# A change to a kernel

A Trainium2 kernel in Tile for eight cores. Each change is traced through the code before it is run; then its result is given, and at the end why.

## The inputs

From the reference program:

~~~python
kernel_name = 'mk_seq_postln_d1_jaxref_r4_e1f632'
~~~

The reference program's inputs, by name, type and shape, before any split over the cores:

~~~text
L0_attn_X: bfloat16 [8, 1024, 256]
L0_attn_W_Q: bfloat16 [256, 256]
L0_attn_W_K: bfloat16 [256, 256]
L0_attn_W_V: bfloat16 [256, 256]
L0_ffn_w_gate: bfloat16 [704, 256]
L0_ffn_w_up: bfloat16 [704, 256]
L0_ffn_w_down: bfloat16 [256, 704]
~~~

## The kernel

This version passes the check below.

~~~python
import math
import numpy as np
import concourse.bass as bass
from concourse import mybir
from concourse.libnrt import get_dma_mask_from_physical, logical_to_physical_core_id
A = mybir.AluOpType
F = mybir.ActivationFunctionType
X = mybir.AxisListType.X
BF = mybir.dt.bfloat16
F16 = mybir.dt.float16
F32 = mybir.dt.float32
U16 = mybir.dt.uint16
P = 128
L = 1024
H = 256
I = 704
NT = L // P
NB_X = H // 16
NB_H = I // 16
WCOLS = 544
def input_shard_spec():
    return {"L0_attn_X": (("core_a", "core_b", "hbm"), None, None)}
def _tables():
    import ml_dtypes
    bf = ml_dtypes.bfloat16
    half = H // 2
    scale_vec = (np.arange(0, H, 2, dtype=np.float32) + 0.4 * H) / (1.4 * H)
    power = np.arange(L, dtype=np.float32) / 512.0
    scale = scale_vec[:, None].astype(np.float64) ** power[None, :]
    inv_freq = (1.0 / 10000.0 ** (np.arange(half, dtype=np.float32) / half)).astype(np.float32)
    ang = (np.arange(L, dtype=np.float32)[None, :] * inv_freq[:, None]).astype(np.float32).astype(np.float64)
    s, c = np.sin(ang), np.cos(ang)
    rope = np.stack([c * scale, s * scale, c / scale, s / scale], axis=1)
    p = np.arange(P)[:, None]
    x = np.arange(15 * P)[None, :]
    d = np.abs(p - x + 7 * P)
    decay = 0.9 ** d.astype(np.float64)
    decay[decay < 1.2e-38] = 0.0
    return rope.astype(bf), decay.astype(bf), np.eye(P).astype(bf)
def kernel(tc, ins, outs):
    nc = tc.nc
    V, S, G, T = nc.vector, nc.scalar, nc.gpsimd, nc.tensor
    out = outs[0]
    groups = [list(range(8))]
    rope_np, decay_np, eye_np = _tables()
    rope_d = nc.inline_tensor(rope_np, name="rope_tab")
    decay_d = nc.inline_tensor(decay_np, name="decay_tab")
    eye_d = nc.inline_tensor(eye_np, name="eye_tab")
    from contextlib import ExitStack
    with ExitStack() as es:
        con = es.enter_context(tc.sbuf_pool(name="con", bufs=1))
        wk = es.enter_context(tc.sbuf_pool(name="wk", bufs=3))
        y4 = es.enter_context(tc.sbuf_pool(name="y4", bufs=4))
        sm = es.enter_context(tc.sbuf_pool(name="sm", bufs=5))
        pS = es.enter_context(tc.psum_pool(name="pS", bufs=2))
        pT = es.enter_context(tc.psum_pool(name="pT", bufs=2))
        pO = es.enter_context(tc.psum_pool(name="pO", bufs=2))
        es.enter_context(tc.manual_schedule())
        ident = con.tile([P, P], BF, name="ident")
        x_sb = con.tile([P, NT, H], BF, name="x_sb")
        wqkv = con.tile([P, 3, 2, H], BF, name="wqkv")
        rope = con.tile([P, 4, L], BF, name="rope")
        decay = con.tile([P, 15 * P], BF, name="decay")
        wgu = con.tile([88, 2, H], BF, name="wgu")
        wd = con.tile([32, I], BF, name="wd")
        mhalf = con.tile([P, 1], F32, name="mhalf")
        wmine = con.tile([P, WCOLS], BF, name="wmine")
        wall = con.tile([P, 8, WCOLS], BF, name="wall")
        hqs = [con.tile([P, 6, P], BF, name="hq%d" % k) for k in range(3)]
        evs = [con.tile([P, 8, H], BF, name="ev%d" % i) for i in range(NT)]
        xin = ins["L0_attn_X"]
        wsrc = [ins[k][:, :].rearrange("(c p) f -> p c f", p=P) for k in ("L0_attn_W_Q", "L0_attn_W_K", "L0_attn_W_V")]
        S.dma_start(out=ident[:], in_=eye_d[:, :])
        for t in range(0, NT, 4):
            nc.sync.dma_start(out=x_sb[:, t:t + 4, :], in_=xin[0, t * P:(t + 4) * P, :].rearrange("(t p) f -> p t f", p=P))
        nc.sync.dma_start(out=wqkv[:, 1], in_=wsrc[1])
        nc.sync.dma_start(out=rope[:, 2:4], in_=rope_d[:, 2:4, :])
        nc.sync.dma_start(out=wqkv[:, 0], in_=wsrc[0])
        nc.sync.dma_start(out=rope[:, 0:2], in_=rope_d[:, 0:2, :])
        nc.sync.dma_start(out=wqkv[:, 2], in_=wsrc[2])
        nc.sync.dma_start(out=decay[:], in_=decay_d[:, :])
        pid = G.partition_id()
        for n, k in enumerate(("L0_ffn_w_gate", "L0_ffn_w_up")):
            src = ins[k][:, :].rearrange("(b j) f -> j b f", j=16)
            G.dma_start(out=wgu[:, n, :], in_=src[bass.ds(pid * 2, 2)])
        src = ins["L0_ffn_w_down"][:, :].rearrange("(b j) f -> j b f", j=16)
        G.dma_start(out=wd[:], in_=src[bass.ds(pid * 2, 2)])
        warm = con.tile([P, 512], BF, name="warm")
        V.memset(warm[:], 0.0)
        G.memset(mhalf[:], -0.5)
        eps = con.tile([P, 1], F32, name="eps")
        G.memset(eps[:], 1e-5)
        G.memset(wmine[:, 352:], 0.0)
        G.memset(wmine[64:, :352], 0.0)
        for k in range(3):
            G.memset(hqs[k][:, 5, 64:], 0.0)
        def scales(m, n, np_, tag):
            sp = sm.tile([np_, n], BF, name="sp_" + tag)
            iv = sm.tile([np_, n], BF, name="iv_" + tag)
            V.tensor_scalar(sp[:], m, 16384.0 / 6.0, 16384.0e-12, A.mult, A.max)
            with nc.allow_low_precision(reason="block scale kept in bf16"):
                V.reciprocal(iv[:], sp[:])
            return sp, iv
        MAGIC = 1.5 * 2.0 ** 32
        def rnd(q):
            u = q.bitcast(U16)
            V.tensor_scalar(u, u, MAGIC, MAGIC, A.add, A.subtract)
        xT = con.tile([P, 2, L], BF, name="xT")
        wps0 = pS.tile([P, L], F32, name="S")
        for k in range(6):
            T.matmul(wps0[:, :512], lhsT=warm[:, :P], rhs=warm[:], start=True, stop=True)
        for h in range(4):
            ps = pO.tile([P, 2, 2, P], BF, name="O") if h % 2 else pT.tile([P, 2, 2, P], BF, name="T")
            for t in range(2):
                for c in range(2):
                    T.transpose(ps[:, c, t], x_sb[:, h * 2 + t, c * P:(c + 1) * P], ident[:])
            (V.tensor_copy if h % 2 else S.copy)(xT[:, :, h * 256:(h + 1) * 256].rearrange("p c (t q) -> p c t q", t=2), ps[:])
        raw, rot, tt = {}, {}, {}
        for nm in "qk":
            raw[nm] = con.tile([P, 2, L], BF, name=nm + "raw")
            rot[nm] = con.tile([P, 2, L], BF, name=nm + "rot")
            tt[nm] = [con.tile([P, 2, L], BF, name=nm + "t%d" % k) for k in range(2)]
        for n, nm in ((1, "k"), (0, "q")):
            for h in range(2):
                ps = pS.tile([P, 2, 512], F32, name="S")
                for eo in range(2):
                    for c in range(2):
                        T.matmul(ps[:, eo], lhsT=wqkv[:, n, c, eo::2], rhs=xT[:, c, h * 512:(h + 1) * 512],
                                 start=c == 0, stop=c == 1)
                S.copy(raw[nm][:, :, h * 512:(h + 1) * 512], ps[:])
        v_sb = con.tile([P, NT, H], BF, name="v_sb")
        for h in range(2):
            ps = pS.tile([P, 4, H], F32, name="S")
            for t in range(4):
                for c in range(2):
                    T.matmul(ps[:, t], lhsT=xT[:, c, (h * 4 + t) * P:(h * 4 + t + 1) * P], rhs=wqkv[:, 2, c],
                             start=c == 0, stop=c == 1)
            S.copy(v_sb[:, h * 4:(h + 1) * 4], ps[:])
        wm = sm.tile([88, 2 * NB_X], F32, name="wm")
        dm = sm.tile([32, NB_H], F32, name="dm")
        wq16 = con.tile([88, 2, H], F16, name="wq16")
        wqb = con.tile([88, 2, H], BF, name="wqb")
        wd16 = con.tile([32, I], F16, name="wd16")
        wdb = con.tile([32, I], BF, name="wdb")
        D = {}
        def gq1():
            V.tensor_reduce(wm[:], wgu[:].rearrange("p g (b j) -> p (g b) j", j=16), X, A.max, apply_absolute_value=True)
        def gq2():
            D["w"] = scales(wm[:], 2 * NB_X, 88, "w")
        def gq3():
            for g in range(2):
                V.tensor_tensor(wq16[:, g].rearrange("p (j b) -> p j b", j=16),
                                wgu[:, g].rearrange("p (b j) -> p j b", j=16),
                                D["w"][1][:, g * 16:(g + 1) * 16].unsqueeze(1).broadcast_to([88, 16, 16]), A.mult)
        def gq4():
            rnd(wq16[:].rearrange("p g f -> p (g f)"))
            for g in range(2):
                G.tensor_tensor(wqb[:, g].rearrange("p (j b) -> p j b", j=16),
                                wq16[:, g].rearrange("p (j b) -> p j b", j=16),
                                D["w"][0][:, g * 16:(g + 1) * 16].unsqueeze(1).broadcast_to([88, 16, 16]), A.mult)
        def dq1():
            V.tensor_reduce(dm[:], wd[:].rearrange("p (b j) -> p b j", j=16), X, A.max, apply_absolute_value=True)
        def dq2():
            D["s"] = scales(dm[:], NB_H, 32, "d")
        def dq3():
            div = D["s"][1]
            V.tensor_tensor(wd16[:].rearrange("p (j b) -> p j b", j=16), wd[:].rearrange("p (b j) -> p j b", j=16),
                            div[:].unsqueeze(1).broadcast_to([32, 16, NB_H]), A.mult)
        def dq4():
            rnd(wd16[:])
            dsp = D["s"][0]
            G.tensor_tensor(wdb[:].rearrange("p (j b) -> p j b", j=16), wd16[:].rearrange("p (j b) -> p j b", j=16),
                            dsp[:].unsqueeze(1).broadcast_to([32, 16, NB_H]), A.mult)
        def rope_part(E, nm, n, lo, hi):
            w = hi - lo
            co = rope[:, 2 * n, lo:hi].unsqueeze(1).broadcast_to([P, 2, w])
            si = rope[:, 2 * n + 1, lo:hi].unsqueeze(1).broadcast_to([P, 2, w])
            rw, t0, t1 = raw[nm][:, :, lo:hi], tt[nm][0], tt[nm][1]
            E.tensor_tensor(t0[:, :, lo:hi], rw, co, A.mult)
            E.tensor_tensor(t1[:, :, lo:hi], rw, si, A.mult)
            E.tensor_tensor(rot[nm][:, 0, lo:hi], t0[:, 0, lo:hi], t1[:, 1, lo:hi], A.subtract)
            E.tensor_tensor(rot[nm][:, 1, lo:hi], t0[:, 1, lo:hi], t1[:, 0, lo:hi], A.add)
        def rope_ops(nm, n, lo, hi):
            w = hi - lo
            co = rope[:, 2 * n, lo:hi].unsqueeze(1).broadcast_to([P, 2, w])
            si = rope[:, 2 * n + 1, lo:hi].unsqueeze(1).broadcast_to([P, 2, w])
            rw, t0, t1 = raw[nm][:, :, lo:hi], tt[nm][0], tt[nm][1]
            return [lambda E: E.tensor_tensor(t0[:, :, lo:hi], rw, co, A.mult),
                    lambda E: E.tensor_tensor(t1[:, :, lo:hi], rw, si, A.mult),
                    lambda E: E.tensor_tensor(rot[nm][:, 0, lo:hi], t0[:, 0, lo:hi], t1[:, 1, lo:hi], A.subtract),
                    lambda E: E.tensor_tensor(rot[nm][:, 1, lo:hi], t0[:, 1, lo:hi], t1[:, 0, lo:hi], A.add)]
        k0, k1, q0 = rope_ops("k", 1, 0, 512), rope_ops("k", 1, 512, L), rope_ops("q", 0, 0, 256)
        k0[0](V)
        k0[1](V)
        k1[1](G)
        k0[2](V)
        k0[3](V)
        k1[0](V)
        q0[0](V)
        q0[1](V)
        k1[2](V)
        k1[3](V)
        q0[2](V)
        q0[3](V)
        rope_part(V, "q", 0, 256, 512)
        rope_part(G, "q", 0, 512, L)
        qr, kr = rot["q"], rot["k"]
        def weights_out():
            wps = pT.tile([P, 1024], BF, name="T")
            for g in range(2):
                for c in range(2):
                    o = (g * 2 + c) * 88
                    T.transpose(wps[:, o:o + 88], wqb[:, g, c * P:(c + 1) * P], ident[:88, :88])
            for c in range(6):
                n = min(P, I - c * P)
                T.transpose(wps[:n, 352 + c * 32:384 + c * 32], wdb[:, c * P:c * P + n], ident[:32, :32])
            S.copy(wmine[:, :512], wps[:, :512])
            S.copy(wmine[:64, 512:], wps[:64, 512:544])
            with tc.collective(replica_groups=groups, shared_outs=[wall[:]], sems=1) as cc:
                inc = cc.remote_dma_broadcast_einops(wall[:], wmine[:], remote_sem=cc.sems[0], repeat="R p f -> S p R f")
                cc.wait_inc(cc.sems[0], inc, acquire=[wall[:]])
        x1 = con.tile([P, NT, H], BF, name="x1")
        x1qT = con.tile([P, NT, 2, P], BF, name="x1qT")
        R = [dict() for _ in range(NT)]
        def a_S(i):
            sps = R[i]["s"] = pS.tile([P, L], F32, name="S")
            for h in range(2):
                for c in range(2):
                    T.matmul(sps[:, h * 512:(h + 1) * 512], lhsT=qr[:, c, i * P:(i + 1) * P],
                             rhs=kr[:, c, h * 512:(h + 1) * 512], start=c == 0, stop=c == 1)
        def a_max(i):
            nm = R[i]["nm"] = sm.tile([P, 1], F32, name="nm")
            V.tensor_reduce(nm[:], R[i]["s"][:], X, A.max, negate=True)
        def a_exp(i):
            pr = R[i]["pr"] = wk.tile([P, L], BF, name="pr")
            ls = R[i]["ls"] = sm.tile([P, 1], F32, name="ls")
            S.activation(pr[:], R[i]["s"][:], F.Exp, bias=R[i]["nm"][:], accum_out=ls[:])
        def a_T(i):
            tp = R[i]["tp"] = pT.tile([P, 1024], BF, name="T")
            for j in range(NT):
                T.transpose(tp[:, j * P:(j + 1) * P], R[i]["pr"][:, j * P:(j + 1) * P], ident[:])
        def a_decay(i):
            pt = R[i]["pt"] = wk.tile([P, L], BF, name="pt")
            V.tensor_tensor(pt[:], R[i]["tp"][:], decay[:, (7 - i) * P:(15 - i) * P], A.mult)
            ri = R[i]["ri"] = sm.tile([P, 1], F32, name="ri")
            V.reciprocal(ri[:], R[i]["ls"][:])
        def a_PV(i):
            op = R[i]["op"] = pO.tile([P, H], F32, name="O")
            pt = R[i]["pt"]
            for j in range(NT):
                T.matmul(op[:], lhsT=pt[:, j * P:(j + 1) * P], rhs=v_sb[:, j], start=j == 0, stop=j == NT - 1)
        def a_y(i):
            y = R[i]["y"] = y4.tile([P, H], BF, name="y")
            R[i]["ys"] = sm.tile([P, 1], F32, name="ys")
            V.scalar_tensor_tensor(y[:], R[i]["op"][:], R[i]["ri"][:], x_sb[:, i], A.mult, A.add,
                                   accum_out=R[i]["ys"][:])
        def st_bn(i, src):
            st = R[i]["st"] = sm.tile([P, 6], F32, name="st")
            V.bn_stats(st[:], src)
        def st_ag(i):
            mv = R[i]["mv"] = sm.tile([P, 2], F32, name="mv")
            V.bn_aggr(mv[:], R[i]["st"][:])
        def st_pow(i):
            mv = R[i]["mv"]
            ve = sm.tile([P, 1], F32, name="ve")
            rs = R[i]["rs"] = sm.tile([P, 1], F32, name="rs")
            G.tensor_scalar(ve[:], mv[:, 1:2], 1e-5, None, A.add)
            G.tensor_tensor(rs[:], ve[:], mhalf[:], A.pow)
            b = R[i]["nb"] = sm.tile([P, 1], F32, name="nb")
            G.tensor_scalar(b[:], mv[:, 0:1], -1.0, rs[:], A.mult, A.mult)
        def a_nm(i):
            b = R[i]["nmean"] = sm.tile([P, 1], F32, name="nmean")
            G.tensor_scalar(b[:], R[i]["ys"][:], -1.0 / H, None, A.mult)
        def a_sq(i):
            R[i]["ssq"] = sm.tile([P, 1], F32, name="ssq")
            sqj = wk.tile([P, H], BF, name="sqj")
            S.activation(sqj[:], R[i]["y"][:], F.Square, bias=R[i]["nmean"][:], accum_out=R[i]["ssq"][:])
        def a_pow(i):
            ve = sm.tile([P, 1], F32, name="ve")
            rs = R[i]["rs"] = sm.tile([P, 1], F32, name="rs")
            G.tensor_scalar(ve[:], R[i]["ssq"][:], 1.0 / H, 1e-5, A.mult, A.add)
            G.tensor_tensor(rs[:], ve[:], mhalf[:], A.pow)
            b = R[i]["nb"] = sm.tile([P, 1], F32, name="nb")
            G.tensor_tensor(b[:], R[i]["nmean"][:], rs[:], A.mult)
        def a_x1(i):
            S.activation(x1[:, i].rearrange("p (j b) -> p b j", j=16), R[i]["y"][:].rearrange("p (b j) -> p b j", j=16),
                         F.Identity, bias=R[i]["nb"][:], scale=R[i]["rs"][:])
        def a_am(i):
            m = R[i]["m"] = sm.tile([P, NB_X], F32, name="m")
            V.tensor_reduce(m[:], x1[:, i].rearrange("p (j b) -> p b j", j=16), X, A.max, apply_absolute_value=True)
        def a_sc(i):
            R[i]["sp"], R[i]["iv"] = scales(R[i]["m"][:], NB_X, P, "x")
        def a_q(i):
            q16 = R[i]["q16"] = wk.tile([P, H], F16, name="q16")
            G.tensor_tensor(q16[:].rearrange("p (j b) -> p j b", j=16), x1[:, i].rearrange("p (j b) -> p j b", j=16),
                            R[i]["iv"][:].unsqueeze(1).broadcast_to([P, 16, NB_X]), A.mult)
        def a_qb(i):
            qb = R[i]["qb"] = wk.tile([P, H], BF, name="qb")
            G.tensor_tensor(qb[:].rearrange("p (j b) -> p j b", j=16), R[i]["q16"][:].rearrange("p (j b) -> p j b", j=16),
                            R[i]["sp"][:].unsqueeze(1).broadcast_to([P, 16, NB_X]), A.mult)
        def a_xT(i):
            tp = R[i]["xtp"] = pT.tile([P, 1024], BF, name="T")
            for c in range(2):
                T.transpose(tp[:, c * P:(c + 1) * P], R[i]["qb"][:, c * P:(c + 1) * P], ident[:])
        def a_ev(i):
            S.copy(x1qT[:, i].rearrange("p c q -> p (c q)"), R[i]["xtp"][:, :H])
        def f_gu(i, hf):
            ps = R[i]["gu%d" % hf] = pS.tile([P, 2, 512], F32, name="S")
            for g in range(2):
                for c in range(2):
                    o = (g * 2 + c) * 88
                    T.matmul(ps[:, g, :352], lhsT=x1qT[:, i, c], rhs=wall[:, hf * 4:(hf + 1) * 4, o:o + 88],
                             start=c == 0, stop=c == 1)
        def f_act(i, hf):
            if hf == 0:
                R[i]["sg"] = wk.tile([P, 2, 352], BF, name="sg")
                R[i]["up"] = wk.tile([P, 2, 352], BF, name="up")
            ps = R[i]["gu%d" % hf]
            S.activation(R[i]["sg"][:, hf], ps[:, 0, :352], F.Silu)
            S.copy(R[i]["up"][:, hf], ps[:, 1, :352])
        def f_mul(i, hf):
            if hf == 0:
                R[i]["hb"] = wk.tile([P, 2, 352], BF, name="hb")
            V.tensor_tensor(R[i]["hb"][:, hf], R[i]["sg"][:, hf], R[i]["up"][:, hf], A.mult)
        def hflat(i):
            return R[i]["hb"][:].rearrange("p a b -> p (a b)").rearrange("p (j b) -> p j b", j=16)
        def f_am(i):
            m = R[i]["mh"] = sm.tile([P, NB_H], F32, name="mh")
            V.tensor_reduce(m[:], hflat(i).rearrange("p j b -> p b j"), X, A.max, apply_absolute_value=True)
        def f_sp(i):
            sp = R[i]["sph"] = sm.tile([P, NB_H], BF, name="sp_h")
            V.tensor_scalar(sp[:], R[i]["mh"][:], 16384.0 / 6.0, 16384.0e-12, A.mult, A.max)
        def f_iv(i):
            iv = R[i]["ivh"] = sm.tile([P, NB_H], BF, name="iv_h")
            with nc.allow_low_precision(reason="block scale kept in bf16"):
                V.reciprocal(iv[:], R[i]["sph"][:])
        def f_xn(i):
            h16 = R[i]["h16"] = wk.tile([P, I], F16, name="h16")
            V.tensor_tensor(h16[:].rearrange("p (j b) -> p j b", j=16), hflat(i),
                            R[i]["ivh"][:].unsqueeze(1).broadcast_to([P, 16, NB_H]), A.mult)
        def f_hq(i):
            hq = hqs[i % 3][:].rearrange("p c q -> p (c q)")[:, :I]
            (V if i == NT - 1 else G).tensor_tensor(hq.rearrange("p (j b) -> p j b", j=16), R[i]["h16"][:].rearrange("p (j b) -> p j b", j=16),
                            R[i]["sph"][:].unsqueeze(1).broadcast_to([P, 16, NB_H]), A.mult)
        def f_T(i):
            tp = R[i]["htp"] = pT.tile([P, 1024], BF, name="T")
            for c in range(6):
                T.transpose(tp[:, c * P:(c + 1) * P], hqs[i % 3][:, c], ident[:])
        def f_ev(i):
            hT = R[i]["hT"] = wk.tile([P, 6, P], BF, name="hT")
            S.copy(hT[:].rearrange("p c q -> p (c q)"), R[i]["htp"][:, :768])
        def f_dn(i):
            zp = R[i]["z"] = pO.tile([P, H], F32, name="O")
            T.matmul(zp[:], lhsT=ident[:], rhs=x1[:, i], start=True, stop=False)
            for c in range(6):
                T.matmul(zp[:], lhsT=R[i]["hT"][:, c], rhs=wall[:, :, 352 + c * 32:384 + c * 32], start=False, stop=c == 5)
        def f_out(i):
            ot = R[i]["ot"] = wk.tile([P, H], BF, name="ot")
            S.activation(ot[:].rearrange("p (b j) -> p j b", j=16), R[i]["z"][:].rearrange("p (j b) -> p j b", j=16),
                         F.Identity, bias=R[i]["nb"][:], scale=R[i]["rs"][:])
        def late_rs(i):
            sd = sm.tile([P, 1], F32, name="sd")
            S.activation(sd[:], R[i]["mv"][:, 1:2], F.Sqrt, bias=eps[:])
            rs = R[i]["rs"] = sm.tile([P, 1], F32, name="rs")
            V.reciprocal(rs[:], sd[:])
        def late_out(i):
            ot = R[i]["ot"] = wk.tile([P, H], BF, name="ot")
            V.tensor_scalar(ot[:].rearrange("p (b j) -> p j b", j=16), R[i]["z"][:].rearrange("p (j b) -> p j b", j=16),
                            R[i]["mv"][:, 0:1], R[i]["rs"][:], A.subtract, A.mult)
        col = {}
        LATE = 5
        def f_send(i):
            cc = col["cc"]
            inc = cc.remote_dma_broadcast_einops(evs[i][:], R[i]["ot"][:], remote_sem=cc.sems[i], repeat="R p f -> S p R f")
            cc.wait_inc(cc.sems[i], inc, acquire=[evs[i][:]])
            nc.sync.dma_start(out=out[:, i * P:(i + 1) * P, :].rearrange("r p f -> p r f"), in_=evs[i][:])
        def late_sends():
            cc = col["cc"]
            for arm in tc.SwitchCoreId([mybir.EngineType.Pool, mybir.EngineType.SP], n=128):
                r = arm.logical % 8
                root = logical_to_physical_core_id(arm.logical - r, 0)
                masks = [get_dma_mask_from_physical(logical_to_physical_core_id(arm.logical - r + k, 0), root) for k in range(8)]
                for i in range(LATE, NT):
                    ot = R[i]["ot"]
                    rows = slice(i * P, (i + 1) * P)
                    if r == 0:
                        if i == LATE:
                            cc.wait_entry_barrier(synchronizes=[])
                        nc.sync.dma_start(out=out[0, rows, :], in_=ot[:])
                        cc.wait_inc(cc.sems[i], sum(bin(m).count("1") for m in masks[1:]), acquire=[evs[i][:]])
                        nc.sync.dma_start(out=out[1:8, rows, :].rearrange("r p f -> p r f"), in_=evs[i][:, 1:8])
                    else:
                        cc.remote_dma(evs[i][:, r], ot[:], remote_sem=cc.sems[i], pid=root % 8, routing_id=arm.pa.rid,
                                      dma_engine_mask=masks[r])
        def at(f, i, *a):
            if 0 <= i < NT:
                f(i, *a)
        def a_r(i):
            rnd(R[i]["q16"][:])
        def f_r(i):
            rnd(R[i]["h16"][:])
        def bn_b(i):
            st_bn(i, R[i]["z"][:])
        FO = 7
        a_S(0)
        a_S(1)
        a_max(0)
        a_exp(0)
        for g in range(NT + FO + 6):
            f = g - FO
            if g == 4:
                weights_out()
            if g == 5:
                col["cc"] = es.enter_context(tc.collective(replica_groups=groups, shared_outs=[e[:] for e in evs], sems=NT))
            at(a_T, g)
            at(a_xT, g - 4)
            at(f_gu, f, 0)
            at(f_gu, f, 1)
            at(a_S, g + 2)
            at(a_x1, g - 2)
            at(a_max, g + 1)
            at(a_exp, g + 1)
            at(a_y, g - 1)
            at(a_nm, g - 1)
            at(a_sq, g - 1)
            at(a_ev, g - 4)
            at(a_r, g - 3)
            at(a_qb, g - 3)
            at(a_decay, g)
            at(a_PV, g)
            at(a_am, g - 2)
            if g == 0:
                gq1()
                gq2()
            if g == 1:
                gq3()
                gq4()
            if g == 2:
                dq1()
                dq2()
            if g == 3:
                dq3()
                dq4()
            at(a_sc, g - 2)
            at(a_pow, g - 1)
            at(a_q, g - 2)
            at(f_hq, f - 2)
            at(f_dn, f - 3)
            at(f_T, f - 2)
            at(f_am, f - 1)
            at(bn_b, f - 4)
            at(f_sp, f - 1)
            if f - 4 >= 0:
                at(st_ag, f - 4)
                at(late_rs if f - 4 >= LATE else st_pow, f - 4)
                if f - 4 >= LATE:
                    at(late_out, f - 4)
            at(f_iv, f - 1)
            at(f_act, f, 0)
            at(f_act, f, 1)
            at(f_mul, f, 0)
            at(f_xn, f - 1)
            at(f_mul, f, 1)
            at(f_r, f - 1)
            at(f_ev, f - 2)
            if f - 4 < LATE:
                at(f_out, f - 4)
                at(f_send, f - 4)
        late_sends()
~~~

## The check

Each version is built for the chip and then run in the instruction-level simulator with its race detector on. The run must end, and the outputs must be finite and agree with the reference within bounds. A version can fail by a data race, a semaphore race, a deadlock, NaN or inf, wrong values, a read of memory that it has not written, or a refusal by the build. The simulator fills memory that was never written with NaN and refuses most reads of bytes that still belong to an earlier tile. Tile gives a tile its slot at its first write; tiles of one tag take their slots in the order in which the code first writes them, while other ready work may be reordered; a deadlock over slots is found when the kernel is built. The race detector takes semaphore waits and drains, with what follows from them, as order. Queue order serves between TensorE's matmuls and transposes, except in the row-tile case below; on another engine it does not order a compute instruction's write after an earlier compute instruction's read, whatever the distance. It also counts as data races, when nothing orders them, two engines on one PSUM bank and 32-partition quadrant, reads included; two matmuls from different row tiles of one tiling mode into one bank and quadrant; and two Pool instructions in which different Q7 cores both read or both write the same 16 partitions, the cores being counted from each operand's start partition. A wait on an engine's compute instruction covers its earlier compute instructions. Most reads of SBUF or PSUM bytes last written under another tensor's name are refused, padding included.

## Change 1, to the kernel above

~~~diff
--- before.py
+++ after.py
@@ -70,7 +70,7 @@
         evs = [con.tile([P, 8, H], BF, name="ev%d" % i) for i in range(NT)]
         xin = ins["L0_attn_X"]
         wsrc = [ins[k][:, :].rearrange("(c p) f -> p c f", p=P) for k in ("L0_attn_W_Q", "L0_attn_W_K", "L0_attn_W_V")]
-        S.dma_start(out=ident[:], in_=eye_d[:, :])
+        G.dma_start(out=ident[:], in_=eye_d[:, :])
         for t in range(0, NT, 4):
             nc.sync.dma_start(out=x_sb[:, t:t + 4, :], in_=xin[0, t * P:(t + 4) * P, :].rearrange("(t p) f -> p t f", p=P))
         nc.sync.dma_start(out=wqkv[:, 1], in_=wsrc[1])
@@ -79,12 +79,12 @@
         nc.sync.dma_start(out=rope[:, 0:2], in_=rope_d[:, 0:2, :])
         nc.sync.dma_start(out=wqkv[:, 2], in_=wsrc[2])
         nc.sync.dma_start(out=decay[:], in_=decay_d[:, :])
-        pid = G.partition_id()
+        pid = S.partition_id()
         for n, k in enumerate(("L0_ffn_w_gate", "L0_ffn_w_up")):
             src = ins[k][:, :].rearrange("(b j) f -> j b f", j=16)
-            G.dma_start(out=wgu[:, n, :], in_=src[bass.ds(pid * 2, 2)])
+            S.dma_start(out=wgu[:, n, :], in_=src[bass.ds(pid * 2, 2)])
         src = ins["L0_ffn_w_down"][:, :].rearrange("(b j) f -> j b f", j=16)
-        G.dma_start(out=wd[:], in_=src[bass.ds(pid * 2, 2)])
+        S.dma_start(out=wd[:], in_=src[bass.ds(pid * 2, 2)])
         warm = con.tile([P, 512], BF, name="warm")
         V.memset(warm[:], 0.0)
         G.memset(mhalf[:], -0.5)
@@ -109,12 +109,56 @@
         wps0 = pS.tile([P, L], F32, name="S")
         for k in range(6):
             T.matmul(wps0[:, :512], lhsT=warm[:, :P], rhs=warm[:], start=True, stop=True)
+        xps = []
         for h in range(4):
             ps = pO.tile([P, 2, 2, P], BF, name="O") if h % 2 else pT.tile([P, 2, 2, P], BF, name="T")
+            xps.append(ps)
             for t in range(2):
                 for c in range(2):
                     T.transpose(ps[:, c, t], x_sb[:, h * 2 + t, c * P:(c + 1) * P], ident[:])
-            (V.tensor_copy if h % 2 else S.copy)(xT[:, :, h * 256:(h + 1) * 256].rearrange("p c (t q) -> p c t q", t=2), ps[:])
+        def x_ev(h):
+            (V.tensor_copy if h % 2 else S.copy)(xT[:, :, h * 256:(h + 1) * 256].rearrange("p c (t q) -> p c t q", t=2), xps[h][:])
+        x_ev(0)
+        x_ev(2)
+        wm = sm.tile([88, 2 * NB_X], F32, name="wm")
+        dm = sm.tile([32, NB_H], F32, name="dm")
+        wq16 = con.tile([88, 2, H], F16, name="wq16")
+        wqb = con.tile([88, 2, H], BF, name="wqb")
+        wd16 = con.tile([32, I], F16, name="wd16")
+        wdb = con.tile([32, I], BF, name="wdb")
+        def wv(t, o=0):
+            return t.rearrange("p (j b) -> p j b", j=16)
+        def wscale(m, n, np_, tag):
+            return (sm.tile([np_, n], BF, name="sp_" + tag), sm.tile([np_, n], BF, name="iv_" + tag))
+        def sc_mul(sp, m):
+            V.tensor_scalar(sp[:], m[:], 16384.0 / 6.0, 16384.0e-12, A.mult, A.max)
+        def sc_inv(iv, sp):
+            with nc.allow_low_precision(reason="block scale kept in bf16"):
+                V.reciprocal(iv[:], sp[:])
+        def gbc(t, g):
+            return t[:, g * 16:(g + 1) * 16].unsqueeze(1).broadcast_to([88, 16, 16])
+        def dbc(t):
+            return t[:].unsqueeze(1).broadcast_to([32, 16, NB_H])
+        wsp, wiv = wscale(wm, 2 * NB_X, 88, "w")
+        dsp, div = wscale(dm, NB_H, 32, "d")
+        x_ev(1)
+        V.tensor_reduce(wm[:], wgu[:].rearrange("p g (b j) -> p (g b) j", j=16), X, A.max, apply_absolute_value=True)
+        x_ev(3)
+        sc_mul(wsp, wm)
+        V.tensor_reduce(dm[:], wd[:].rearrange("p (b j) -> p b j", j=16), X, A.max, apply_absolute_value=True)
+        sc_inv(wiv, wsp)
+        sc_mul(dsp, dm)
+        for g in range(2):
+            G.tensor_tensor(wv(wq16[:, g]), wgu[:, g].rearrange("p (b j) -> p j b", j=16), gbc(wiv, g), A.mult)
+        def wq_a():
+            sc_inv(div, dsp)
+            rnd(wq16[:].rearrange("p g f -> p (g f)"))
+            V.tensor_tensor(wv(wd16[:]), wd[:].rearrange("p (b j) -> p j b", j=16), dbc(div), A.mult)
+        def wq_b():
+            rnd(wd16[:])
+            for g in range(2):
+                G.tensor_tensor(wv(wqb[:, g]), wv(wq16[:, g]), gbc(wsp, g), A.mult)
+            G.tensor_tensor(wv(wdb[:]), wv(wd16[:]), dbc(dsp), A.mult)
         raw, rot, tt = {}, {}, {}
         for nm in "qk":
             raw[nm] = con.tile([P, 2, L], BF, name=nm + "raw")
@@ -136,41 +180,6 @@
                     T.matmul(ps[:, t], lhsT=xT[:, c, (h * 4 + t) * P:(h * 4 + t + 1) * P], rhs=wqkv[:, 2, c],
                              start=c == 0, stop=c == 1)
             S.copy(v_sb[:, h * 4:(h + 1) * 4], ps[:])
-        wm = sm.tile([88, 2 * NB_X], F32, name="wm")
-        dm = sm.tile([32, NB_H], F32, name="dm")
-        wq16 = con.tile([88, 2, H], F16, name="wq16")
-        wqb = con.tile([88, 2, H], BF, name="wqb")
-        wd16 = con.tile([32, I], F16, name="wd16")
-        wdb = con.tile([32, I], BF, name="wdb")
-        D = {}
-        def gq1():
-            V.tensor_reduce(wm[:], wgu[:].rearrange("p g (b j) -> p (g b) j", j=16), X, A.max, apply_absolute_value=True)
-        def gq2():
-            D["w"] = scales(wm[:], 2 * NB_X, 88, "w")
-        def gq3():
-            for g in range(2):
-                V.tensor_tensor(wq16[:, g].rearrange("p (j b) -> p j b", j=16),
-                                wgu[:, g].rearrange("p (b j) -> p j b", j=16),
-                                D["w"][1][:, g * 16:(g + 1) * 16].unsqueeze(1).broadcast_to([88, 16, 16]), A.mult)
-        def gq4():
-            rnd(wq16[:].rearrange("p g f -> p (g f)"))
-            for g in range(2):
-                G.tensor_tensor(wqb[:, g].rearrange("p (j b) -> p j b", j=16),
-                                wq16[:, g].rearrange("p (j b) -> p j b", j=16),
-                                D["w"][0][:, g * 16:(g + 1) * 16].unsqueeze(1).broadcast_to([88, 16, 16]), A.mult)
-        def dq1():
-            V.tensor_reduce(dm[:], wd[:].rearrange("p (b j) -> p b j", j=16), X, A.max, apply_absolute_value=True)
-        def dq2():
-            D["s"] = scales(dm[:], NB_H, 32, "d")
-        def dq3():
-            div = D["s"][1]
-            V.tensor_tensor(wd16[:].rearrange("p (j b) -> p j b", j=16), wd[:].rearrange("p (b j) -> p j b", j=16),
-                            div[:].unsqueeze(1).broadcast_to([32, 16, NB_H]), A.mult)
-        def dq4():
-            rnd(wd16[:])
-            dsp = D["s"][0]
-            G.tensor_tensor(wdb[:].rearrange("p (j b) -> p j b", j=16), wd16[:].rearrange("p (j b) -> p j b", j=16),
-                            dsp[:].unsqueeze(1).broadcast_to([32, 16, NB_H]), A.mult)
         def rope_part(E, nm, n, lo, hi):
             w = hi - lo
             co = rope[:, 2 * n, lo:hi].unsqueeze(1).broadcast_to([P, 2, w])
@@ -401,24 +410,24 @@
             rnd(R[i]["h16"][:])
         def bn_b(i):
             st_bn(i, R[i]["z"][:])
-        FO = 7
+        FO = 6
         a_S(0)
         a_S(1)
         a_max(0)
         a_exp(0)
         for g in range(NT + FO + 6):
             f = g - FO
-            if g == 4:
+            if g == 3:
                 weights_out()
             if g == 5:
                 col["cc"] = es.enter_context(tc.collective(replica_groups=groups, shared_outs=[e[:] for e in evs], sems=NT))
             at(a_T, g)
             at(a_xT, g - 4)
-            at(f_gu, f, 0)
-            at(f_gu, f, 1)
             at(a_S, g + 2)
             at(a_x1, g - 2)
             at(a_max, g + 1)
+            if g == 0:
+                wq_a()
             at(a_exp, g + 1)
             at(a_y, g - 1)
             at(a_nm, g - 1)
@@ -428,19 +437,11 @@
             at(a_qb, g - 3)
             at(a_decay, g)
             at(a_PV, g)
+            at(f_gu, f, 0)
+            at(f_gu, f, 1)
             at(a_am, g - 2)
             if g == 0:
-                gq1()
-                gq2()
-            if g == 1:
-                gq3()
-                gq4()
-            if g == 2:
-                dq1()
-                dq2()
-            if g == 3:
-                dq3()
-                dq4()
+                wq_b()
             at(a_sc, g - 2)
             at(a_pow, g - 1)
             at(a_q, g - 2)
@@ -465,5 +466,9 @@
             at(f_ev, f - 2)
             if f - 4 < LATE:
                 at(f_out, f - 4)
-                at(f_send, f - 4)
+            if f - 5 < LATE:
+                at(f_send, f - 5)
+            if f == NT:
+                dummy = sm.tile([P, 1], F32, name="sd")
+                S.activation(dummy[:], eps[:], F.Sqrt)
         late_sends()
~~~

### Trace

1. The diff, hunk by hunk.
- Head DMAs: `ident` moves from the S queue to G; `pid`, both `wgu` loads and the `wd` load move from G to S.
- Transposed x: the four `ps` tiles (pT, pO, pT, pO) are kept in `xps` and evicted by `x_ev` in the order 0, 2, 1, 3.
- Weight quantization: `gq1..dq4` are replaced by straight-line code plus `wq_a` and `wq_b`; the tags are still `wm`, `dm`, `sp_w`, `iv_w`, `sp_d`, `iv_d`; the `wq16` multiply goes from V to G.
- Loop: `FO` 7 to 6; `weights_out` at g=3; `wq_a` and `wq_b` at g=0; `f_gu` moves behind `a_PV`.
- Tail: `f_send` one trip after `f_out`; a `dummy` Sqrt in tag `sd` at f==8.

2. Head DMAs. `S.dma_start(out=wgu[:, n, :], in_=src[bass.ds(pid * 2, 2)])` takes [2, 44, 256] from DRAM into [88, 256]. For core 7, rows 14 and 15 of j lie within 16. Is a plain copy legal from S? The Trainium skill ties cast and accumulate to the software path; both sides are bf16 tiles of plain loads with nothing accumulated, so a scalar-queue copy fits. The slowest dimensions 88 and 2 give two engines, and some hundred 512-byte runs are far below 65,535 descriptors. `pid` is now obtained on S and used only by these three S DMAs, so no other engine reads that register. `ident` via G is a static plain copy. Its readers are T instructions that Tile makes wait. Closed.

3. `x_ev`. Can four live tiles block T? pT has two slots (h=0, 2) and pO has two (h=1, 3); all four first writes find a slot. S evicts 0 and 2, V evicts 1 and 3, in separate banks. The closure indexes `xps[h]`, not the loop's last `ps`. xT columns 0..255, 256..511, 512..767 and 768..1023 are all written before `wqkv` matmuls that read them, which wait. Closed.

4. Head quantization. V runs `x_ev(1)`, reduce wm, `x_ev(3)`, `sc_mul(wsp, wm)`, reduce dm, `sc_inv(wiv, wsp)`, `sc_mul(dsp, dm)`. Reads before writes? wm is written by the reduce, wsp by `sc_mul`, wiv by `sc_inv`; G's multiply then reads wiv and wgu. `div` is written in `wq_a` by `sc_inv(div, dsp)` before its use. The V wait on wgu rests on an S DMA issued before S reaches `x_ev(0)`, so no cycle.

5. Operands of the moved multiply: `wv(wq16[:, g])` is [88, 16, 16]; the wgu view is [88, 16, 16]; `gbc(wiv, g)` takes columns 0..15 or 16..31 of 32 and broadcasts to [88, 16, 16]. All are SBUF, start at partition 0, bf16 inputs with an fp16 output. `a_q` is the same kind of G instruction, and PSUM is not involved. Each Q7 core serves its own partitions of every operand, so no cross-core access arises. The `wd16` views are [32, 16, 44], as before.

6. Pool order: wq16 (two), `k1[1](G)`, the q part 512..L, then wqb and wdb. Does V wait on G while G waits on V? G's wq16 needs wiv, issued on V before the rope. `k1[2](V)` needs `k1[1](G)`, which needs raw k from S and the earlier wq16. At g=0 `rnd(wq16)` on V needs G's first two instructions. G's wqb needs that rnd; wdb needs `rnd(wd16)`. Everything points backward in code order, so no cycle. The order rnd, then wqb, crosses engines and Tile tracks both tensors. Closed.

7. `weights_out` at g=3 reads wqb and wdb, written at g=0. The pT sequence is T(1), T(2), wps, T(3), T(4), xT(0). wps needs T(1), released by `a_decay(1)` in g=1. T(3) needs T(2), released by `a_decay(2)`. T(4) takes the wps slot, emptied by the two `S.copy` into wmine. xT(0) takes T(3), released by `a_decay(3)`. At g=8, xT(4) and f_T(0): the former slots are T(7) and xT(3), whose readers stand in g=7. Later, f_T(7) at g=15 follows f_T(6) and f_T(5), both copied by then. No stall without an earlier releaser.

8. pS with FO=6. Could `f_gu(0, 1)` take a slot whose reader comes later? At g=5 `a_S(7)` is the last score tile; `a_max(6)` and `a_exp(6)` are in that same trip. At g=6, `f_gu(0, 0)` takes S(6)'s slot and `f_gu(0, 1)` takes S(7)'s, whose readers `a_max(7)` and `a_exp(7)` stand earlier in trip 6, because `f_gu` is now behind them. T meets first `a_T(6)`, `a_xT(2)` and `a_PV(6)`. `a_exp(7)` on S stands behind `a_x1(4)`, which needs `a_pow(4)` of trip 5; nothing there needs the `f_gu`. At g=7, `f_gu(1, 0)` needs `f_act(0, 0)` of trip 6. At g=13, `f_gu(7, *)` needs `f_act(6, *)` of g=12. Closed by the moved lines.

9. Data of `f_gu(0)` at g=6: `x1qT[:, 0]` is written by `a_ev(0)` at g=4; `wall` is acquired by the collective of g=3. The next collective opens at g=5, after the first `with` has closed. The gap from `weights_out` to the first `f_gu` is three trips, as it was from 4 to 7.

10. pO: `a_PV` ends at g=7; `f_dn(i)` is at g=i+9. z(0) and z(1) follow op(6) and op(7), whose `a_y` are at g=7 and 8. z(2) at g=11 needs `f_out(0)` at g=10. For i≥5, z(7) at g=16 needs `late_out(5)` at g=15. Closed.

11. Shared `rs`, `nb`, `ve` tags (five slots): `a_pow(7)` is at g=8 and `a_x1(7)` reads at g=9; `st_pow(0)` comes at g=10. Each later tile's predecessor five back is already read.

12. Sends. `f_out(i)` is at f=i+4 and `f_send(i)` at f=i+5, so sends 0..4 fall at f=5..9, g=11..15. The guard `if f - 5 < LATE` lets negatives through, but `at` drops them. With FO=6 the last g is 19 and f is 13, so `f-4` reaches 7 at f=11. Tag `ot` has three slots: ot3 at f=7 needs send 0 (f=5); ot5 at f=9 needs send 2 (f=7); ot7 at f=11 needs send 4 (f=9). ot5..7 stay for `late_sends`. Each `cc.sems[i]` still has one broadcast and one wait, or the late arm's increments; no semaphore is shared anew.

13. `dummy`: `eps` is set by `G.memset(eps[:], 1e-5)`; Sqrt of it is finite. Tag `sd` gets dummy, then late 5, 6, 7: four tiles for five slots. A tile with no reader is released after its write. No new space, since the tag already existed.

14. Space: no new buffer or tag has been added. Values: the multiply on G has the same inputs and fp16 output as before, and the rounding add and subtract is untouched.

15. Weighing. No step left a fault. The riskiest new access is `f_gu(0, 1)` at g=6 taking S(7)'s slot; it is closed by `at(a_max, g + 1)` and `at(a_exp, g + 1)` now standing before `at(f_gu, f, 1)`. What remains is small risk in the runtime-offset loads on the S queue. The forecast is a pass.

Verdict before the run: it passes the check (chance of passing: 88 in 100).

### Result

The version passed the check.

## Why change 1 passed

A near version read memory that it had not written, or went out of bounds:

~~~text
concourse.bass_interp.WorkerFailure: Worker process crashed during simulation: 1 (exit code 1), 2 (exit code 1), 3 (exit code 1), 4 (exit code 1), 5 (exit code 1), 6 (exit code 1), 7 (exit code 1), 8 (exit code 1)
Worker 1 raised RuntimeError: Attempt to read data for sbuf tensor xT_162 (id: 29) accessed memory that's partially uninitialized
(The other workers' errors are in this exception's `raised`, and on stderr.)
~~~

From that version to this one:

~~~diff
--- before.py
+++ after.py
@@ -121,25 +121,4 @@
         x_ev(0)
         x_ev(2)
-        raw, rot, tt = {}, {}, {}
-        for nm in "qk":
-            raw[nm] = con.tile([P, 2, L], BF, name=nm + "raw")
-            rot[nm] = con.tile([P, 2, L], BF, name=nm + "rot")
-            tt[nm] = [con.tile([P, 2, L], BF, name=nm + "t%d" % k) for k in range(2)]
-        for n, nm in ((1, "k"), (0, "q")):
-            for h in range(2):
-                ps = pS.tile([P, 2, 512], F32, name="S")
-                for eo in range(2):
-                    for c in range(2):
-                        T.matmul(ps[:, eo], lhsT=wqkv[:, n, c, eo::2], rhs=xT[:, c, h * 512:(h + 1) * 512],
-                                 start=c == 0, stop=c == 1)
-                S.copy(raw[nm][:, :, h * 512:(h + 1) * 512], ps[:])
-        v_sb = con.tile([P, NT, H], BF, name="v_sb")
-        for h in range(2):
-            ps = pS.tile([P, 4, H], F32, name="S")
-            for t in range(4):
-                for c in range(2):
-                    T.matmul(ps[:, t], lhsT=xT[:, c, (h * 4 + t) * P:(h * 4 + t + 1) * P], rhs=wqkv[:, 2, c],
-                             start=c == 0, stop=c == 1)
-            S.copy(v_sb[:, h * 4:(h + 1) * 4], ps[:])
         wm = sm.tile([88, 2 * NB_X], F32, name="wm")
         dm = sm.tile([32, NB_H], F32, name="dm")
@@ -181,4 +160,25 @@
                 G.tensor_tensor(wv(wqb[:, g]), wv(wq16[:, g]), gbc(wsp, g), A.mult)
             G.tensor_tensor(wv(wdb[:]), wv(wd16[:]), dbc(dsp), A.mult)
+        raw, rot, tt = {}, {}, {}
+        for nm in "qk":
+            raw[nm] = con.tile([P, 2, L], BF, name=nm + "raw")
+            rot[nm] = con.tile([P, 2, L], BF, name=nm + "rot")
+            tt[nm] = [con.tile([P, 2, L], BF, name=nm + "t%d" % k) for k in range(2)]
+        for n, nm in ((1, "k"), (0, "q")):
+            for h in range(2):
+                ps = pS.tile([P, 2, 512], F32, name="S")
+                for eo in range(2):
+                    for c in range(2):
+                        T.matmul(ps[:, eo], lhsT=wqkv[:, n, c, eo::2], rhs=xT[:, c, h * 512:(h + 1) * 512],
+                                 start=c == 0, stop=c == 1)
+                S.copy(raw[nm][:, :, h * 512:(h + 1) * 512], ps[:])
+        v_sb = con.tile([P, NT, H], BF, name="v_sb")
+        for h in range(2):
+            ps = pS.tile([P, 4, H], F32, name="S")
+            for t in range(4):
+                for c in range(2):
+                    T.matmul(ps[:, t], lhsT=xT[:, c, (h * 4 + t) * P:(h * 4 + t + 1) * P], rhs=wqkv[:, 2, c],
+                             start=c == 0, stop=c == 1)
+            S.copy(v_sb[:, h * 4:(h + 1) * 4], ps[:])
         def rope_part(E, nm, n, lo, hi):
             w = hi - lo
~~~

Splitting the eviction into `x_ev` leaves columns of `xT` unwritten for a while, and this is where the change could most easily have broken. `x_ev(0)` and `x_ev(2)` write columns 0 to 255 and 512 to 767. Columns 256 to 511 and 768 to 1023 wait for `x_ev(1)` and `x_ev(3)`, which stand among the new V work.

In the passing version both calls come before the first `rhs=xT[:, c, h * 512:(h + 1) * 512]`. Tile therefore sees a writer for each column and makes the matmul wait.

The near version traced the k, q and v matmuls right after `x_ev(2)`. With h=0 the first of them reads columns 0 to 511, half unwritten. For columns 256 to 511 no earlier write exists to wait for, and the run stopped with "data for sbuf tensor xT_162 (id: 29) accessed memory that's partially uninitialized". The message does not name the reader, but only these matmuls read `xT`, and the k matmul with h=0 is the first of them in code order.

The deciding rule is that dependencies follow the order in which the code is traced, and the simulator refuses unwritten bytes. The first part comes from Tile, the second from the message. The kernel before the change was protected because each eviction stood inside the h loop that made its transposes.

The trace in hindsight. Step 3 decided it: it puts all four column ranges of `xT` before the matmuls that read them, which is the property the near version lacks. Its ranking in step 15 chose the pS slot of `f_gu(0, 1)` as the riskiest access; that slot was also sound, but the near version shows the `xT` order to be the place that breaks. The pass settles the doubt left open there about the runtime-offset loads on S, for the build and the simulator only. No run on a chip is shown.

To carry over. When the eviction of a transposed operand is split into calls placed among other work, check that every column range has been written, in code order, before the first matmul that reads across them.
